# Merging the two groups' expert passes into one pinned pipeline, with the second bias read in place and the returns spread through its steps

A Trainium2 kernel in Tile, reviewed for correctness before it was run.

## The reference

~~~python
import numpy as np
import jax
import jax.numpy as jnp
def _softmax(x, axis=-1):
    return jax.nn.softmax(x, axis=axis)
def _gelu(x):
    return jax.nn.gelu(x, approximate=True)
def _silu(x):
    return jax.nn.silu(x)
def _sigmoid(x):
    return jax.nn.sigmoid(x)
def _layernorm(x, axis=-1, eps=1e-05):
    m = jnp.mean(x, axis=axis, keepdims=True)
    v = jnp.var(x, axis=axis, keepdims=True)
    return (x - m) / jnp.sqrt(v + eps)
def _scatter_add(tgt, idx, src, axis=0):
    return tgt.at[idx].add(src)
def _segment_sum(src, seg, n):
    return jax.ops.segment_sum(src, seg, n)
kernel_name = 'mk_macaron_d1_jaxref_r8_32f7de'
def setup_inputs(seed: int=0):
    np.random.seed(seed)
    _w = jnp.asarray
    def _L0_attn_setup():
        import jax, jax.numpy as jnp
        import numpy as np
        B, T, C = (2, 256, 128)
        NH = 16
        HD = C // NH
        def build_alibi_bias(n_head, max_len):
            slopes = jnp.arange(1, n_head + 1, dtype=jnp.float32) / n_head
            ar = jnp.arange(max_len, dtype=jnp.float32)
            return slopes[:, None, None] * (ar[None, None, :] - ar[None, :, None])
        key = jax.random.key(seed)
        ks = jax.random.split(key, 7)
        s = 0.02
        return {'x': jax.random.normal(ks[0], (B, T, C), dtype=jnp.float32), 'q_w': jax.random.normal(ks[1], (C, C), dtype=jnp.float32) * s, 'q_b': jnp.zeros((C,), dtype=jnp.float32), 'kv_w': jax.random.normal(ks[2], (C, 2 * C), dtype=jnp.float32) * s, 'kv_b': jnp.zeros((2 * C,), dtype=jnp.float32), 'o_w': jax.random.normal(ks[3], (C, C), dtype=jnp.float32) * s, 'o_b': jnp.zeros((C,), dtype=jnp.float32)}
    _L0_attn_in = _L0_attn_setup()
    def _L0_ffn_setup():
        import jax, jax.numpy as jnp
        import numpy as np
        from jax.scipy.linalg import expm
        B, S, D, E, K, NROT = (2, 256, 128, 8, 2, 3)
        EPS = 1e-05
        def _gelu(x):
            return jax.nn.gelu(x, approximate=False)
        def _forward(x, ln_gamma, ln_beta, abel_w, abel_b, moe_gate_w, moe_gate_b, ew1, eb1, ew2, eb2, gens, gc_w, gc_b):
            residual = x
            mu = jnp.mean(x, axis=-1, keepdims=True)
            var = jnp.mean((x - mu) ** 2, axis=-1, keepdims=True)
            xn = (x - mu) * jax.lax.rsqrt(var + EPS) * ln_gamma + ln_beta
            abel_out = _gelu(xn @ abel_w + abel_b)
            logits = xn @ moe_gate_w + moe_gate_b
            topw, topi = jax.lax.top_k(logits, K)
            topw = jax.nn.softmax(topw, axis=-1)
            w_dense = jnp.sum(jax.nn.one_hot(topi, E, dtype=xn.dtype) * topw[..., None], axis=-2)
            h = _gelu(jnp.einsum('bsd,edh->ebsh', xn, ew1) + eb1[:, None, None, :])
            eo = jnp.einsum('ebsh,ehd->ebsd', h, ew2) + eb2[:, None, None, :]
            moe_out = jnp.einsum('ebsd,bse->bsd', eo, w_dense)
            for i in range(NROT):
                moe_out = moe_out @ expm(gens[i])
            combined = jnp.concatenate([abel_out, moe_out], axis=-1)
            gate = jax.nn.sigmoid(combined @ gc_w + gc_b)
            mixed = abel_out * (1.0 - gate) + moe_out * gate
            return residual + mixed
        key = jax.random.key(seed)
        ks = jax.random.split(key, 16)
        sc = 0.02
        x = jax.random.normal(ks[0], (B, S, D), jnp.float32)
        ln_gamma = 1.0 + sc * jax.random.normal(ks[1], (D,), jnp.float32)
        ln_beta = sc * jax.random.normal(ks[2], (D,), jnp.float32)
        abel_w = sc * jax.random.normal(ks[3], (D, D), jnp.float32)
        abel_b = sc * jax.random.normal(ks[4], (D,), jnp.float32)
        moe_gate_w = sc * jax.random.normal(ks[5], (D, E), jnp.float32)
        moe_gate_b = sc * jax.random.normal(ks[6], (E,), jnp.float32)
        ew1 = sc * jax.random.normal(ks[7], (E, D, 2 * D), jnp.float32)
        eb1 = sc * jax.random.normal(ks[8], (E, 2 * D), jnp.float32)
        ew2 = sc * jax.random.normal(ks[9], (E, 2 * D, D), jnp.float32)
        eb2 = sc * jax.random.normal(ks[10], (E, D), jnp.float32)
        g = sc * jax.random.normal(ks[11], (NROT, D, D), jnp.float32)
        gens = 0.5 * (g - jnp.swapaxes(g, -1, -2))
        gc_w = sc * jax.random.normal(ks[12], (2 * D, 1), jnp.float32)
        gc_b = sc * jax.random.normal(ks[13], (1,), jnp.float32)
        return dict(x=x, ln_gamma=ln_gamma, ln_beta=ln_beta, abel_w=abel_w, abel_b=abel_b, moe_gate_w=moe_gate_w, moe_gate_b=moe_gate_b, ew1=ew1, eb1=eb1, ew2=ew2, eb2=eb2, gens=gens, gc_w=gc_w, gc_b=gc_b)
    _L0_ffn_in = _L0_ffn_setup()
    _d = {'L0_attn_x': _L0_attn_in['x'], 'L0_attn_q_w': _L0_attn_in['q_w'], 'L0_attn_q_b': _L0_attn_in['q_b'], 'L0_attn_kv_w': _L0_attn_in['kv_w'], 'L0_attn_kv_b': _L0_attn_in['kv_b'], 'L0_attn_o_w': _L0_attn_in['o_w'], 'L0_attn_o_b': _L0_attn_in['o_b'], 'L0_ffn_ln_gamma': _L0_ffn_in['ln_gamma'], 'L0_ffn_ln_beta': _L0_ffn_in['ln_beta'], 'L0_ffn_abel_w': _L0_ffn_in['abel_w'], 'L0_ffn_abel_b': _L0_ffn_in['abel_b'], 'L0_ffn_moe_gate_w': _L0_ffn_in['moe_gate_w'], 'L0_ffn_moe_gate_b': _L0_ffn_in['moe_gate_b'], 'L0_ffn_ew1': _L0_ffn_in['ew1'], 'L0_ffn_eb1': _L0_ffn_in['eb1'], 'L0_ffn_ew2': _L0_ffn_in['ew2'], 'L0_ffn_eb2': _L0_ffn_in['eb2'], 'L0_ffn_gens': _L0_ffn_in['gens'], 'L0_ffn_gc_w': _L0_ffn_in['gc_w'], 'L0_ffn_gc_b': _L0_ffn_in['gc_b']}
    _x0 = _d['L0_attn_x']
    _d['L0_attn_x'] = jax.random.normal(jax.random.fold_in(jax.random.key(seed), 1), (8, 512, 128), dtype=_x0.dtype)
    del _x0
    return _d
def reference(L0_attn_x, L0_attn_q_w, L0_attn_q_b, L0_attn_kv_w, L0_attn_kv_b, L0_attn_o_w, L0_attn_o_b, L0_ffn_ln_gamma, L0_ffn_ln_beta, L0_ffn_abel_w, L0_ffn_abel_b, L0_ffn_moe_gate_w, L0_ffn_moe_gate_b, L0_ffn_ew1, L0_ffn_eb1, L0_ffn_ew2, L0_ffn_eb2, L0_ffn_gens, L0_ffn_gc_w, L0_ffn_gc_b):
    def _L0_attn_ref(x, q_w, q_b, kv_w, kv_b, o_w, o_b):
        import jax, jax.numpy as jnp
        import numpy as np
        B, T, C = (2, 256, 128)
        NH = 16
        HD = C // NH
        def build_alibi_bias(n_head, max_len):
            slopes = jnp.arange(1, n_head + 1, dtype=jnp.float32) / n_head
            ar = jnp.arange(max_len, dtype=jnp.float32)
            return slopes[:, None, None] * (ar[None, None, :] - ar[None, :, None])
        Bx, Tx, Cx = x.shape
        q = (x @ q_w + q_b).reshape(Bx, Tx, NH, HD).transpose(0, 2, 1, 3)
        kv = (x @ kv_w + kv_b).reshape(Bx, Tx, 2, NH, HD).transpose(2, 0, 3, 1, 4)
        k, v = (kv[0], kv[1])
        att = jnp.einsum('bhqd,bhkd->bhqk', q, k) * (1.0 / np.sqrt(HD))
        att = att + build_alibi_bias(NH, Tx)[None]
        causal = jnp.tril(jnp.ones((Tx, Tx), dtype=bool))
        att = jnp.where(causal[None, None], att, -jnp.inf)
        att = jax.nn.softmax(att, axis=-1)
        y = jnp.einsum('bhqk,bhkd->bhqd', att, v)
        y = y.transpose(0, 2, 1, 3).reshape(Bx, Tx, Cx)
        return y @ o_w + o_b
    def _L0_ffn_ref(x, ln_gamma, ln_beta, abel_w, abel_b, moe_gate_w, moe_gate_b, ew1, eb1, ew2, eb2, gens, gc_w, gc_b):
        import jax, jax.numpy as jnp
        import numpy as np
        from jax.scipy.linalg import expm
        B, S, D, E, K, NROT = (2, 256, 128, 8, 2, 3)
        EPS = 1e-05
        def _gelu(x):
            return jax.nn.gelu(x, approximate=False)
        def _forward(x, ln_gamma, ln_beta, abel_w, abel_b, moe_gate_w, moe_gate_b, ew1, eb1, ew2, eb2, gens, gc_w, gc_b):
            residual = x
            mu = jnp.mean(x, axis=-1, keepdims=True)
            var = jnp.mean((x - mu) ** 2, axis=-1, keepdims=True)
            xn = (x - mu) * jax.lax.rsqrt(var + EPS) * ln_gamma + ln_beta
            abel_out = _gelu(xn @ abel_w + abel_b)
            logits = xn @ moe_gate_w + moe_gate_b
            topw, topi = jax.lax.top_k(logits, K)
            topw = jax.nn.softmax(topw, axis=-1)
            w_dense = jnp.sum(jax.nn.one_hot(topi, E, dtype=xn.dtype) * topw[..., None], axis=-2)
            h = _gelu(jnp.einsum('bsd,edh->ebsh', xn, ew1) + eb1[:, None, None, :])
            eo = jnp.einsum('ebsh,ehd->ebsd', h, ew2) + eb2[:, None, None, :]
            moe_out = jnp.einsum('ebsd,bse->bsd', eo, w_dense)
            for i in range(NROT):
                moe_out = moe_out @ expm(gens[i])
            combined = jnp.concatenate([abel_out, moe_out], axis=-1)
            gate = jax.nn.sigmoid(combined @ gc_w + gc_b)
            mixed = abel_out * (1.0 - gate) + moe_out * gate
            return residual + mixed
        return _forward(x, ln_gamma, ln_beta, abel_w, abel_b, moe_gate_w, moe_gate_b, ew1, eb1, ew2, eb2, gens, gc_w, gc_b)
    x = L0_attn_x
    x = x + 0.5 * _L0_ffn_ref(_layernorm(x, axis=-1), L0_ffn_ln_gamma, L0_ffn_ln_beta, L0_ffn_abel_w, L0_ffn_abel_b, L0_ffn_moe_gate_w, L0_ffn_moe_gate_b, L0_ffn_ew1, L0_ffn_eb1, L0_ffn_ew2, L0_ffn_eb2, L0_ffn_gens, L0_ffn_gc_w, L0_ffn_gc_b)
    x = x + _L0_attn_ref(_layernorm(x, axis=-1), L0_attn_q_w, L0_attn_q_b, L0_attn_kv_w, L0_attn_kv_b, L0_attn_o_w, L0_attn_o_b)
    x = x + 0.5 * _L0_ffn_ref(_layernorm(x, axis=-1), L0_ffn_ln_gamma, L0_ffn_ln_beta, L0_ffn_abel_w, L0_ffn_abel_b, L0_ffn_moe_gate_w, L0_ffn_moe_gate_b, L0_ffn_ew1, L0_ffn_eb1, L0_ffn_ew2, L0_ffn_eb2, L0_ffn_gens, L0_ffn_gc_w, L0_ffn_gc_b)
    return x
_drawn_inputs = setup_inputs
def setup_inputs(seed=0):
    import zlib
    import numpy as np
    out = dict(_drawn_inputs(seed))
    spreads = {'L0_attn_q_b': (0.0, 0.8), 'L0_attn_kv_b': (0.0, 0.529), 'L0_attn_o_b': (0.0, 0.1)}
    factors = {'L0_attn_q_w': 8.0,
     'L0_attn_kv_w': 3.245,
     'L0_ffn_ln_gamma': 8.0,
     'L0_ffn_ln_beta': 8.0,
     'L0_ffn_abel_b': 8.0,
     'L0_ffn_moe_gate_w': 7.639,
     'L0_ffn_moe_gate_b': 8.0,
     'L0_ffn_ew1': 7.527,
     'L0_ffn_eb1': 8.0,
     'L0_ffn_ew2': 7.393,
     'L0_ffn_eb2': 8.0,
     'L0_ffn_gens': 8.0,
     'L0_ffn_gc_w': 8.0}
    for name, (base, spread) in spreads.items():
        noise = np.random.default_rng([zlib.crc32(name.encode()), seed]).standard_normal(out[name].shape)
        drawn = base * np.exp(spread * noise) if base else spread * noise
        out[name] = jnp.asarray(drawn.astype(out[name].dtype))
    for name, factor in factors.items():
        out[name] = (out[name] * factor).astype(out[name].dtype)
    return out
~~~

## The kernel before

This version passed the check below.

Parts that the change does not touch are left out, as marked.

~~~python
from contextlib import ExitStack
import concourse.bass as bass
import concourse.tile as tile
from concourse import mybir
from concourse.masks import make_identity
from concourse._compat import with_exitstack
F32 = mybir.dt.float32
I32 = mybir.dt.int32
AF = mybir.ActivationFunctionType
ALU = mybir.AluOpType
AX = mybir.AxisListType
PSUM = bass.MemoryType.PSUM
DRAM = bass.MemoryType.DRAM
P = 128
NB, S = 8, 512
TT = S // P
NH, HD = 16, 8
NG, GH = 4, 4
NE = 8
NHH = 2
NROT = 3
EPS = 1e-5
NEG = -1.0e30
SQUARINGS = 20
GROUP = 4
SLOTS, CHUNKS = 256, 2
TILES = (2 * GROUP * S + NE * (SLOTS - 1)) // SLOTS
AHEAD = 4
MAXT = GROUP * S // SLOTS
PO = P + 1
E_B1, E_W2 = NHH * P, NHH * P + NHH
E_B2 = E_W2 + NHH * PO
RECORD = E_B2 + PO
R_KEY, R_QUERY, R_MAX, R_STEP = 8, 9, 10, 16
C_GAMMA, C_BETA, C_ABEL, C_GCA, C_GCM = 0, 1, 2, 3, 4
C_QB, C_KB, C_EB1, N_COLS = 5, 9, 13, 29
W_GATE, W_VB, W_OB, W_GCB, N_ROWS = 0, 8, 136, 264, 265
# ... lines 38 to 57 left out
):
    nc = tc.nc
    V, A, G, T = nc.vector, nc.scalar, nc.gpsimd, nc.tensor
    const = ctx.enter_context(tc.tile_pool(name="const", bufs=1))
    stat = ctx.enter_context(tc.tile_pool(name="stat", bufs=2))
    work = ctx.enter_context(tc.tile_pool(name="work", bufs=2))
    slots = ctx.enter_context(tc.tile_pool(name="slots", bufs=1, space=DRAM))
    passing = ExitStack()
    early = passing.enter_context(tc.tile_pool(name="early", bufs=1))
    xs = [const.tile([P, TT, P], F32, name=f"x{b}", tag=f"x{b}") for b in range(NB)]
    def load_x(b):
        nc.sync.dma_start(out=xs[b], in_=x[b].rearrange("(t p) d -> p t d", p=P))
    def load(shape, src, name):
        t = const.tile(shape, F32, name=name, tag=name)
        nc.sync.dma_start(out=t, in_=src)
        return t
    def load_early(shape, src, name):
        t = early.tile(shape, F32, name=name, tag=name)
# ... lines 76 to 84 left out
    xd = [slots.tile([TILES * SLOTS, P], F32, name=f"xd{g}", tag=f"xd{g}") for g in range(2)]
    yd = [slots.tile([TILES * SLOTS, PO], F32, name=f"yd{g}", tag=f"yd{g}") for g in range(2)]
    blank = early.tile([P, P], F32, name="blank", tag="blank")
# ... lines 88 to 99 left out
    rec = const.tile([P, NE, RECORD], F32, name="rec", tag="rec")
# ... lines 101 to 106 left out
    ident = const.tile([P, P], F32, name="ident", tag="ident")
    make_identity(nc, ident)
    eps_c = const.tile([P, 1], F32, name="eps_c", tag="eps_c")
    G.memset(eps_c, EPS)
    eps2_c = const.tile([P, 1], F32, name="eps2_c", tag="eps2_c")
    G.memset(eps2_c, EPS * EPS)
    eye2 = early.tile([P, 2, P], F32, name="eye2", tag="eye2")
    for i in range(2):
        G.tensor_copy(eye2[:, i, :], ident)
    mask_q = const.tile([P, S], F32, name="mask_q", tag="mask_q")
# ... lines 117 to 121 left out
    half_gcb = const.tile([P, 1], F32, name="half_gcb", tag="half_gcb")
    V.tensor_scalar(half_gcb, rw[:, W_GCB : W_GCB + 1], 0.5, None, ALU.mult)
    ones = const.tile([P, P], F32, name="ones", tag="ones")
    G.memset(ones, 1.0)
    less = const.tile([P, P], F32, name="less", tag="less")
# ... lines 127 to 131 left out
    full = const.tile([P, TILES], F32, name="full", tag="full")
# ... lines 133 to 136 left out
    before_e = const.tile([P, NE, NE], F32, name="before_e", tag="before_e")
# ... lines 138 to 142 left out
    pin = tc.keep_in_program_order
    def mm(*args, **kw):
        pin(T.matmul(*args, **kw))
    def tp(*args):
        pin(T.transpose(*args))
    rotx = const.tile([P, PO], F32, name="rotx", tag="rotx")
    def rotation_steps(psum):
        def pair(name, bufs=1):
            return early.tile([P, 2, P], F32, name=name, tag=name.split("_")[0], bufs=bufs)
        def product(left, right, name):
            pp = psum.tile([P, 2, P], F32, name=name, tag="misc")
# ... lines 154 to 159 left out
        for i in each:
            V.tensor_scalar(b[i][:, 0, :], gn[:, i, :], 0.5**SQUARINGS, None, ALU.mult)
            pt = psum.tile([P, 2, P], F32, name=f"rt{i}", tag="misc")
# ... lines 163 to 194 left out
        acc = early.tile([P, PO], F32, name="ra0", tag="ra0")
        pg = psum.tile([P, PO], F32, name="rg", tag="misc")
# ... lines 197 to 199 left out
        for i in range(NROT - 2, -1, -1):
            pp = psum.tile([P, PO], F32, name=f"rr{i}", tag="misc")
            mm(pp, turn[i][:, 1, :], acc, start=True, stop=True)
            acc = rotx if i == 0 else early.tile([P, PO], F32, name=f"ra{i}", tag=f"ra{i}")
            V.tensor_copy(acc, pp)
            yield
    w2T = early.tile([P, NE * NHH, P], F32, name="w2T", tag="w2T")
    e2T = early.tile([P, NE], F32, name="e2T", tag="e2T")
    def records_before(psum):
# ... lines 209 to 211 left out
        pe = psum.tile([P, NE], F32, name="pe2", tag="misc")
# ... lines 213 to 215 left out
        for k in range(0, NE * NHH, 4):
            pt = psum.tile([P, 4, P], F32, name=f"pw2_{k}", tag="misc")
# ... lines 218 to 221 left out
    def records_after(psum):
        for e in range(NE):
            pp = psum.tile([P, 3, PO], F32, name=f"pr2_{e}", tag="misc")
# ... lines 225 to 229 left out
    xTs = [const.tile([P, S], F32, name=f"xT{b}", tag=f"xT{b}") for b in range(NB)]
    made, xhs_f = {}, {}
    def f_stats(n, bs):
        name = f"{n}_{bs[0]}"
        w = len(bs) * TT
        st = stat.tile([P, w, 6], F32, name=f"st{name}", tag=f"st{w}")
        mv = stat.tile([P, w, 2], F32, name=f"mv{name}", tag=f"mv{w}")
        rs = stat.tile([P, 2, w], F32, name=f"rs{name}", tag=f"rs{w}")
        nm = stat.tile([P, w], F32, name=f"nm{name}", tag=f"nm{w}")
        cf = stat.tile([P, 2, w], F32, name=f"cf{name}", tag=f"cf{w}")
# ... lines 240 to 252 left out
    def f_norm(n, b):
        rs, nm, cf, j = made[n, b]
        xh = work.tile([P, TT, P], F32, name=f"xh{n}_{b}", tag="xh", bufs=NB)
# ... lines 256 to 273 left out
    def f_turn(n, b, psum):
        pt = psum.tile([P, TT, P], F32, name=f"pt{n}_{b}", tag="misc")
# ... lines 276 to 281 left out
    NT = GROUP * TT
    logits, sorts, sent = {}, {}, {}
    def f_logits(n, b, psum):
        g, i = divmod(b, GROUP)
        if i == 0:
            logits[n, g] = stat.tile([P, NT, NE], F32, name=f"lg{n}_{g}", tag="lg")
        pl = psum.tile([P, TT, NE], F32, name=f"pl{n}_{b}", tag="misc")
# ... lines 289 to 294 left out
    def f_sort(n, g, psum):
        def r3(name):
            return stat.tile([P, NT, NE], F32, name=f"{name}{n}_{g}", tag=name, bufs=1)
        def r2(name):
            return stat.tile([P, NT], F32, name=f"{name}{n}_{g}", tag=name, bufs=1)
        def wide(ap):
            return ap.unsqueeze(2).to_broadcast([P, NT, NE])
        rank_b = rk.unsqueeze(1).to_broadcast([P, NT, NE])
        lg = logits[n, g]
        def pick(lg, k):
            top, hot, first = r2(f"top{k}"), r3(f"hot{k}"), r2(f"first{k}")
            V.tensor_reduce(top, lg, AX.X, ALU.max)
            V.tensor_tensor(hot, lg, wide(top), ALU.is_equal)
            V.tensor_tensor(hot, hot, rank_b, ALU.mult)
            V.tensor_reduce(first, hot, AX.X, ALU.max)
            V.tensor_tensor(hot, hot, wide(first), ALU.is_equal)
            return top, hot
        top1, hot1 = pick(lg, 1)
        rest = r3("rest")
        V.scalar_tensor_tensor(rest, hot1, -3.0e38, lg, ALU.mult, ALU.add)
        top2, hot2 = pick(rest, 2)
        sums = [
            stat.tile([P, NT, NE], F32, name=f"sum{n}_{g}_{i}", tag=f"sum{i}", bufs=1)
# ... lines 318 to 328 left out
        pc = psum.tile([P, NT + 1, NE], F32, name=f"pc{n}_{g}", tag="misc")
        flat = pc[:, 0:NT, :].rearrange("p t e -> p (t e)")
        mm(pc[:, NT, :], ones, upto[:, NT - 1, :], start=True, stop=True)
        mm(flat, ones, upto.rearrange("p t e -> p (t e)"), start=True, stop=False)
        mm(flat, less, both.rearrange("p t e -> p (t e)"), start=False, stop=True)
        some = stat.tile([P, NE, MAXT], F32, name=f"some{n}_{g}", tag="some", bufs=1)
        tiles = stat.tile([P, NE], F32, name=f"tiles{n}_{g}", tag="tiles", bufs=1)
        prior = stat.tile([P, NE, NE], F32, name=f"prior{n}_{g}", tag="prior", bufs=1)
        base = stat.tile([P, NE], F32, name=f"base{n}_{g}", tag="base", bufs=1)
        V.tensor_tensor(
            some, pc[:, NT, :].unsqueeze(2).to_broadcast([P, NE, MAXT]),
            full[:, 0:MAXT].unsqueeze(1).to_broadcast([P, NE, MAXT]), ALU.is_gt,
        )
        V.tensor_reduce(tiles, some, AX.X, ALU.add)
        V.tensor_tensor(
            prior, tiles.unsqueeze(1).to_broadcast([P, NE, NE]), before_e, ALU.mult
        )
        V.tensor_reduce(base, prior, AX.X, ALU.add)
        place = r3("place")
        V.tensor_tensor(
            place, pc[:, 0:NT, :], base.unsqueeze(1).to_broadcast([P, NT, NE]), ALU.add
        )
        at = stat.tile([P, 2, NT], F32, name=f"at{n}_{g}", tag="at", bufs=1)
        for k, hot in enumerate((hot1, hot2)):
            V.tensor_tensor(rest, hot, place, ALU.mult)
            V.tensor_reduce(at[:, k, :], rest, AX.X, ALU.add)
        to = stat.tile([P, 2, NT], I32, name=f"to{n}_{g}", tag="to")
        V.tensor_copy(to, at)
        ends = stat.tile([P, NE], F32, name=f"ends{n}_{g}", tag="ends", bufs=1)
        V.scalar_tensor_tensor(ends, tiles, float(SLOTS), base, ALU.mult, ALU.add)
        over = stat.tile([1, TILES, NE], F32, name=f"over{n}_{g}", tag="over", bufs=1)
        who = stat.tile([1, TILES], F32, name=f"who{n}_{g}", tag="who", bufs=1)
        whose = stat.tile([1, TILES], I32, name=f"whose{n}_{g}", tag="whose")
        V.tensor_tensor(
            over, full[0:1, :].unsqueeze(2).to_broadcast([1, TILES, NE]),
            ends[0:1, :].unsqueeze(1).to_broadcast([1, TILES, NE]), ALU.is_ge,
        )
        V.tensor_reduce(who, over, AX.X, ALU.add)
        V.tensor_scalar(whose, who, float(NE - 1), None, ALU.min)
        d = r2("d")
        wts = stat.tile([P, 2, NT], F32, name=f"wts{n}_{g}", tag="wts")
        V.tensor_sub(d, top1, top2)
        A.activation(d, d, AF.Tanh, scale=0.5)
        V.tensor_scalar(wts[:, 0, :], d, 0.5, 0.5, ALU.mult, ALU.add)
        V.tensor_scalar(wts[:, 1, :], d, -0.5, 0.5, ALU.mult, ALU.add)
        sorts[n, g] = (to, whose, wts)
    def f_send(n, b, t):
        g, i = divmod(b, GROUP)
        to, key = sorts[n, g][0], f"send{n}_{g}"
        for k in range(2):
            j = i * TT + t
            d = G.indirect_dma_start(
                out=xd[g], out_offset=bass.IndirectOffsetOnAxis(to[:, k, j : j + 1], 0),
                in_=xhs_f[n, b][:, t, :], in_offset=None,
            )
            pin(d)
            tc.declare_no_dep(d.ins, group=key, reason="rows of different pairs")
            tc.add_to_no_dep_group(key, d.ins)
            sent.setdefault((n, g), []).append(d.ins.name)
    beside = {}
    def f_beside(n, b, ps_h, ps_m, sb):
        ab = ps_h.tile([P, S], F32, name=f"ab{n}_{b}", tag="misc" if ps_h is ps_m else "hid")
        mm(ab, aw, xTs[b], start=True, stop=True)
        aT = sb.tile([P, S], F32, name=f"aT{n}_{b}", tag="aT")
        A.activation(aT, ab, AF.Gelu, bias=cs[:, C_ABEL : C_ABEL + 1])
        yield
        pa = ps_m.tile([P, TT, P], F32, name=f"pa{n}_{b}", tag="misc")
        for t in range(TT):
# ... lines 397 to 399 left out
        pz = ps_m.tile([P, TT], F32, name=f"pz{n}_{b}", tag="misc")
        for t in range(TT):
            mm(
                pz[:, t : t + 1], aT[:, t * P : (t + 1) * P], cs[:, C_GCA : C_GCA + 1],
                start=True, stop=True,
            )
        z = stat.tile([P, TT], F32, name=f"z{n}_{b}", tag="z", bufs=NB)
        V.tensor_copy(z, pz)
        V.scalar_tensor_tensor(xs[b], a, 0.5, xs[b], ALU.mult, ALU.add)
        beside[b] = (a, z)
    def f_experts(n, g, pools, tasks):
        whose = sorts[n, g][1]
        got, key = {}, f"back{n}_{g}"
        def fetch(t):
            e = nc.sync.value_load(whose[0:1, t : t + 1], min_val=0, max_val=NE - 1)
            r = pools["sb"].tile([P, RECORD], F32, name=f"r{n}_{g}_{t}", tag="record", bufs=AHEAD + 1)
            nc.sync.dma_start(out=r, in_=rec[:, bass.ds(e, 1), :].rearrange("p o c -> p (o c)"))
            xr = pools["sb"].tile([P, CHUNKS, P], F32, name=f"xr{n}_{g}_{t}", tag="xr", bufs=AHEAD + 1)
            d = nc.sync.dma_start(
                out=xr,
                in_=xd[g][t * SLOTS : (t + 1) * SLOTS, :].rearrange("(c p) d -> p c d", p=P),
            )
            for name in sent[n, g]:
                tc.add_manual_dep(
                    d.ins, name,
                    mybir.DependencyInfo(mybir.DependencyClass.Sync, mybir.DependencyReason.DATA),
                    reason="sorted rows",
                )
            got[t] = [r, xr]
        def turn(t):
            r, xr = got[t]
            pt = pools["misc"].tile([P, CHUNKS, P], F32, name=f"px{n}_{g}_{t}", tag="misc")
            for c in range(CHUNKS):
                tp(pt[:, c, :], xr[:, c, :], ident)
            xT = pools["sb"].tile([P, SLOTS], F32, name=f"xs{n}_{g}_{t}", tag="xsT", bufs=3)
            V.tensor_scalar(
                xT, pt.rearrange("p c q -> p (c q)"),
                cs[:, C_GAMMA : C_GAMMA + 1], cs[:, C_BETA : C_BETA + 1], ALU.mult, ALU.add,
            )
            got[t].append(xT)
        def first(t, c):
            r, xT = got[t][0], got[t][2]
            if c == 0:
                got[t].append(
                    pools["sb"].tile([P, NHH, SLOTS], F32, name=f"hs{n}_{g}_{t}", tag="hs", bufs=3)
                )
            ph = pools["hid"].tile([P, S], F32, name=f"ph{n}_{g}_{t}_{c}", tag="hid")
            mm(ph[:, :SLOTS], r[:, c * P : (c + 1) * P], xT, start=True, stop=True)
            A.activation(
                got[t][3][:, c, :], ph[:, :SLOTS], AF.Gelu, bias=r[:, E_B1 + c : E_B1 + c + 1]
            )
        def second(t):
            r, hs = got[t][0], got[t][3]
            po = pools["out"].tile([P, CHUNKS, PO], F32, name=f"po{n}_{g}_{t}", tag="out")
            for c in range(CHUNKS):
                for k in range(NHH):
                    mm(
                        po[:, c, :], hs[:, k, c * P : (c + 1) * P],
                        r[:, E_W2 + k * PO : E_W2 + (k + 1) * PO],
                        start=(k == 0), stop=(k == NHH - 1),
                    )
            y = pools["sb"].tile([P, CHUNKS, PO], F32, name=f"y{n}_{g}_{t}", tag="y", bufs=3)
            V.tensor_tensor(
                y, po, r[:, E_B2:RECORD].unsqueeze(1).to_broadcast([P, CHUNKS, PO]), ALU.add
            )
            nc.sync.dma_start(
                out=yd[g][t * SLOTS : (t + 1) * SLOTS, :].rearrange("(c p) d -> p c d", p=P),
                in_=y,
            )
            del got[t]
        for t in range(AHEAD):
            fetch(t)
        for s in range(TILES + 3):
            if s + AHEAD < TILES:
                fetch(s + AHEAD)
            if s < TILES:
                turn(s)
            if 0 <= s - 1 < TILES:
                first(s - 1, 0)
                first(s - 1, 1)
            if 0 <= s - 3 < TILES:
                second(s - 3)
            for f, *args in tasks.pop(s, ()):
                f(*args)
        assert not tasks
    back = {}
    def f_fetch(n, b, t, pool, bufs):
        g, i = divmod(b, GROUP)
        to = sorts[n, g][0]
        if t == 0:
            back[b] = [
                pool.tile([P, TT, PO], F32, name=f"ye{n}_{b}_{k}", tag=f"ye{k}", bufs=bufs)
                for k in range(2)
            ]
        for k in range(2):
            j = i * TT + t
            pin(G.indirect_dma_start(
                out=back[b][k][:, t, :], out_offset=None, in_=yd[g],
                in_offset=bass.IndirectOffsetOnAxis(to[:, k, j : j + 1], 0),
            ))
    def f_mix(n, b, last):
        g, i = divmod(b, GROUP)
        wts = sorts[n, g][2]
        a, z = beside[b]
        ys = back[b]
        js = slice(i * TT, (i + 1) * TT)
        m = ys[0]
        for k in range(2):
            V.tensor_tensor(
                ys[k], ys[k], wts[:, k, js].unsqueeze(2).to_broadcast([P, TT, PO]), ALU.mult
            )
        V.tensor_add(m, m, ys[1])
        gt = stat.tile([P, TT], F32, name=f"gt{n}_{b}", tag="gt")
        V.tensor_add(gt, z, m[:, :, P])
        A.activation(gt, gt, AF.Tanh, bias=half_gcb, scale=0.5)
        V.tensor_scalar(gt, gt, 0.25, 0.25, ALU.mult, ALU.add)
        V.tensor_sub(a, m[:, :, 0:P], a)
        for t in range(TT):
            V.scalar_tensor_tensor(
                xs[b][:, t, :], a[:, t, :], gt[:, t : t + 1], xs[b][:, t, :], ALU.mult, ALU.add
            )
        if last:
            nc.sync.dma_start(out=out[b].rearrange("(t p) d -> p t d", p=P), in_=xs[b])
    def f_first(between):
        with ExitStack() as ph:
            psum = ph.enter_context(tc.tile_pool(name="fps", bufs=8, space=PSUM))
            rot = rotation_steps(psum)
            rb = records_before(psum)
            def go(k):
                for _ in range(k):
                    next(rot, None)
            def route(b):
                f_norm(0, b)
                f_turn(0, b, psum)
                f_logits(0, b, psum)
            groups = [tuple(range(g * GROUP, (g + 1) * GROUP)) for g in range(2)]
            go(1)
            f_stats(0, groups[0])
            go(2)
            for b in groups[0]:
                route(b)
            go(1)
            f_sort(0, 0, psum)
            for b in groups[0]:
                for t in range(TT):
                    f_send(0, b, t)
            for b in groups[0]:
                f_half(0, b)
            go(1)
            f_stats(0, groups[1])
            go(1)
            for b in groups[1]:
                route(b)
                go(1)
            f_sort(0, 1, psum)
            for b in groups[1]:
                for t in range(TT):
                    f_send(0, b, t)
            for b in groups[1]:
                f_half(0, b)
            go(1)
            for b in range(NB):
                next(rb, None)
                for _ in f_beside(0, b, psum, psum, early):
                    go(1)
                go(1)
            for _ in rot:
                pass
            for _ in rb:
                pass
            records_after(psum)
        passing.close()
        with ExitStack() as ph:
            pools = f_pools(0, ph)
            f_experts(0, 0, pools, {})
            for b in groups[0]:
                for t in range(TT):
                    f_fetch(0, b, t, work, 1)
                f_mix(0, b, False)
            f_experts(0, 1, pools, between(pools["misc"]))
    def f_pools(n, ph):
        pools = {
            k: ph.enter_context(tc.tile_pool(name=f"f{n}{k}", bufs=i, space=PSUM))
            for k, i in (("misc", 2), ("hid", 4), ("out", 2))
        }
        pools["sb"] = ph.enter_context(tc.tile_pool(name=f"f{n}sb", bufs=2))
        return pools
    def f_second():
        with ExitStack() as ph:
            pools = f_pools(1, ph)
            n, b = 1, NB - 1
            sides = {b: f_beside(n, b, pools["hid"], pools["misc"], pools["sb"]) for b in range(NB)}
            def side(b):
                next(sides[b], None)
            tasks = {
                0: [(f_norm, n, b)],
                1: [(f_turn, n, b, pools["misc"])],
                2: [(f_logits, n, b, pools["misc"])],
                3: [(f_sort, n, 1, pools["misc"])],
                4: [(f_send, n, i, t) for i in range(GROUP, NB) for t in range(TT)],
                5: [(f_half, n, b)],
            }
            for i in range(NB):
                tasks.setdefault(5 + 2 * i, []).append((side, i))
                tasks.setdefault(6 + 2 * i, []).append((side, i))
            f_stats(n, (b,))
            f_experts(n, 0, pools, tasks)
            for b in range(GROUP):
                for t in range(TT):
                    f_fetch(n, b, t, pools["sb"], 2)
                f_mix(n, b, True)
            f_experts(n, 1, pools, {})
            for b in range(GROUP, NB):
                for t in range(TT):
                    f_fetch(n, b, t, pools["sb"], 2)
                f_mix(n, b, True)
    qs = [const.tile([P, NG, S], F32, name=f"qs{i}", tag=f"qs{i}") for i in range(2)]
    ks = [const.tile([P, NG, S], F32, name=f"ks{i}", tag=f"ks{i}") for i in range(2)]
    qk_b = const.tile([P, 2], F32, name="qk_b", tag="qk_b")
    qk_c = const.tile([P, 2, P], F32, name="qk_c", tag="qk_c")
    zrow = early.tile([GH * NG, S], F32, name="zrow", tag="zrow")
    mrow = early.tile([NG, S], F32, name="mrow", tag="mrow")
    steps_q = early.tile([32, S], F32, name="steps_q", tag="steps_q")
    steps_k = early.tile([32, S], F32, name="steps_k", tag="steps_k")
    zeros = slots.tile([GH, NG, S], F32, name="zeros", tag="zeros")
    def constants():
        G.memset(zrow, 0.0)
        G.memset(mrow, -1.0)
        nc.sync.dma_start(out=zeros.rearrange("j g s -> (j g) s"), in_=zrow)
        G.memset(steps_q, 1.0)
        G.affine_select(
# ... lines 631 to 642 left out
        for i in range(2):
            nc.sync.dma_start(
                out=qs[i], in_=alibi_q.unsqueeze(1).to_broadcast([P, NG, S])
            )
            nc.sync.dma_start(out=ks[i], in_=alibi_k)
            for j in range(GH):
                r = slice(32 * j + R_STEP, 32 * j + 32)
                for to, steps in ((qs[i], steps_q), (ks[i], steps_k)):
                    nc.sync.dma_start(
                        out=to[r, :, :],
                        in_=steps[R_STEP:32, :].unsqueeze(1).to_broadcast([32 - R_STEP, NG, S]),
                    )
                m = 32 * j + R_MAX
                nc.sync.dma_start(out=ks[i][m : m + 1, :, :], in_=mrow)
        for g in range(NG):
            for j in range(GH):
                h = g * GH + j
                nc.sync.dma_start(
                    out=qk_b[h * HD : (h + 1) * HD, :],
                    in_=cols[32 * j : 32 * j + HD, C_QB : C_QB + 2 * NG]
                    .rearrange("d (s g) -> d s g", s=2)[:, :, g],
                )
        scale = HD**-0.5
        V.tensor_scalar(qk_b[:, 0:1], qk_b[:, 0:1], scale, None, ALU.mult)
        for side in range(2):
            for g in range(NG):
                V.tensor_scalar(
                    qk_c[:, side, g * 32 : (g + 1) * 32].rearrange("p (j d) -> p j d", d=HD),
                    qkw[:, side, g, :].rearrange("p (j r) -> p j r", r=32)[:, :, 0:HD],
                    scale if side == 0 else 1.0, None, ALU.mult,
                )
    vas = [const.tile([P, TT, NH, 32], F32, name=f"va{i}", tag=f"va{i}") for i in range(2)]
# ... lines 675 to 678 left out
    def statistics(bs, name):
        w = len(bs) * TT
        st = stat.tile([P, w, 6], F32, name=f"cst{name}", tag=f"cst{name}", bufs=1)
        mv = stat.tile([P, w, 2], F32, name=f"cmv{name}", tag=f"cmv{name}", bufs=1)
        rs = stat.tile([P, w], F32, name=f"crs{name}", tag=f"crs{name}", bufs=1)
        nm = stat.tile([P, w], F32, name=f"cnm{name}", tag=f"cnm{name}", bufs=1)
        for i, b in enumerate(bs):
            for t in range(TT):
                V.bn_stats(st[:, i * TT + t, :], xs[b][:, t, :])
        for t in range(w):
            V.bn_aggr(mv[:, t, :], st[:, t, :])
        A.activation(rs, mv[:, :, 1], AF.Sqrt, bias=eps_c)
        V.reciprocal(rs, rs)
        V.scalar_tensor_tensor(nm, mv[:, :, 0], -1.0, rs, ALU.mult, ALU.mult)
        for i, b in enumerate(bs):
            norms[b] = (rs, nm, i * TT)
    def normalise(b):
        rs, nm, j = norms[b]
        xh = work.tile([P, TT, P], F32, name=f"ah{b}", tag="ah")
        for t in range(TT):
            k = slice(j + t, j + t + 1)
            A.activation(
                xh[:, t, :], xs[b][:, t, :], AF.Identity, bias=nm[:, k], scale=rs[:, k]
            )
        pin(G.tensor_tensor(
            xs[b], xs[b],
            rw[:, W_OB : W_OB + P].unsqueeze(1).to_broadcast([P, TT, P]), ALU.add,
        ))
        xhs[b] = xh
    def turn(b, ps_x):
        pt = ps_x.tile([P, TT, P], F32, name=f"apt{b}", tag="misc")
        for t in range(TT):
            tp(pt[:, t, :], xhs[b][:, t, :], ident)
        hT = work.tile([P, S], F32, name=f"hT{b}", tag="hT")
        A.copy(hT, pt.rearrange("p t q -> p (t q)"))
        hTs[b] = hT
    def spread(b, side, ps_x):
        pp = ps_x.tile([P, S], F32, name=f"pp{b}_{side}", tag="misc")
        mm(pp, qk_c[:, side, :], hTs[b], start=True, stop=True)
        t = work.tile([P, S], F32, name=f"qk{b}_{side}", tag="qk")
        A.activation(t, pp, AF.Identity, bias=qk_b[:, side : side + 1])
        d = slots.tile([P, S], F32, name=f"qkd{b}_{side}", tag=f"qkd{side}", bufs=2)
        nc.sync.dma_start(out=d, in_=t)
        to = (qs, ks)[side][b % 2]
        for j in range(GH):
# ... lines 724 to 731 left out
    def values(b, ps_x):
        va = vas[b % 2]
        pv = ps_x.tile([P, TT, P], F32, name=f"pv{b}", tag="misc")
# ... lines 735 to 745 left out
    def attention():
        with ExitStack() as ph:
            once = ph.enter_context(tc.tile_pool(name="aonce", bufs=1))
            two = ph.enter_context(tc.tile_pool(name="atwo", bufs=2))
            prob = ph.enter_context(tc.tile_pool(name="aprob", bufs=2))
            ps_a = ph.enter_context(tc.tile_pool(name="apsa", bufs=3, space=PSUM))
            ps_b = ph.enter_context(tc.tile_pool(name="apsb", bufs=3, space=PSUM))
            ps_x = ph.enter_context(tc.tile_pool(name="apsx", bufs=2, space=PSUM))
            junk = once.tile([P, S], F32, name="junk", tag="junk")
            yss, mxs, prs, pys = {}, {}, {}, {}
            PACKS_A = ((0, 1), (2,), (3,))
            PACKS_B = ((0,), (1,), (2, 3))
            FILLS = 3 * GH
            LAG = FILLS + 8
            UNITS = NB * NG
            def fill_a(u, f):
                b, g = divmod(u, NG)
                pack, j = PACKS_A[f // GH], f % GH
                if f == 0:
                    mxs[u] = two.tile([P, GH, TT], F32, name=f"mx{u}", tag="mx")
                q, k, r = qs[b % 2], ks[b % 2], slice(32 * j, 32 * j + 32)
                sa = ps_a.tile([P, S], F32, name=f"sa{u}_{f}", tag="sa")
# ... lines 768 to 782 left out
            def maxima(u):
                b, g = divmod(u, NG)
                pm = ps_x.tile([GH * TT, P], F32, name=f"pm{u}", tag="misc")
                tp(pm, mxs[u].rearrange("p j i -> p (j i)"), ident)
                t = two.tile([GH * TT, P], F32, name=f"mr{u}", tag="mr")
# ... lines 788 to 794 left out
            def fill_b(u, f):
# ... lines 796 to 799 left out
                if f % GH == 0:
                    prs[u, p] = prob.tile([P, GH, width], F32, name=f"pr{u}_{p}", tag=f"pr{p}")
                pr = prs[u, p]
                q, k, r = qs[b % 2], ks[b % 2], slice(32 * j, 32 * j + 32)
                sb = ps_b.tile([P, S], F32, name=f"sb{u}_{f}", tag="sb")
                at = 0
                for kt in pack:
                    n = S - kt * P
                    mm(
                        sb[:, at : at + n], k[r, g, kt * P : (kt + 1) * P], q[r, g, kt * P :],
                        start=True, stop=True,
                    )
                    at += n
                A.activation(pr[:, j, :], sb[:, :width], AF.Exp)
                if f % GH == GH - 1:
                    at = 0
                    for kt in pack:
                        pin(G.affine_select(
                            out=pr[:, :, at : at + P], in_=pr[:, :, at : at + P],
                            pattern=[[0, GH], [1, P]], compare_op=ALU.is_ge, fill=0.0,
# ... lines 820 to 822 left out
            def weigh(u, p):
                b, g = divmod(u, NG)
                if p == 0:
                    pys[u] = ps_x.tile([P, S], F32, name=f"py{u}", tag="misc")
# ... lines 827 to 835 left out
            def leave(u):
                yT = two.tile([P, S], F32, name=f"yT{u}", tag="yT")
                A.copy(yT, pys[u])
                pys[u] = yT
            def divide(u):
                b, g = divmod(u, NG)
                if g == 0:
                    yss[b] = two.tile([P, TT, NH, HD], F32, name=f"ys{b}", tag="ys")
                pt = ps_x.tile([P, TT, GH, 32], F32, name=f"pyt{u}", tag="misc")
                for t in range(TT):
                    tp(
                        pt[:, t, :, :].rearrange("p j r -> p (j r)"),
                        pys[u][:, t * P : (t + 1) * P], ident,
                    )
                rc = two.tile([P, TT, GH], F32, name=f"rc{u}", tag="rc")
                V.reciprocal(rc, pt[:, :, :, HD])
                V.tensor_tensor(
                    yss[b][:, :, g * GH : (g + 1) * GH, :], pt[:, :, :, 0:HD],
                    rc.unsqueeze(3).to_broadcast([P, TT, GH, HD]), ALU.mult,
                )
            yos = {}
            def turn_back(b):
                pt = ps_x.tile([P, TT, P], F32, name=f"pyT{b}", tag="misc")
                for t in range(TT):
                    tp(pt[:, t, :], yss[b][:, t, :, :].rearrange("p h d -> p (h d)"), ident)
                yT = two.tile([P, TT, P], F32, name=f"yo{b}", tag="yo")
                A.copy(yT, pt)
                yos[b] = yT
            def project(b):
                po = ps_x.tile([P, TT, P], F32, name=f"apo{b}", tag="misc")
                for t in range(TT):
                    mm(po[:, t, :], yos[b][:, t, :], ow, start=True, stop=True)
                V.tensor_add(xs[b], xs[b], po)
            todo = {}
            def at(slot, f, *args):
                todo.setdefault(slot, []).append((f, args))
            def before(b, slot):
                at(slot, normalise, b)
                at(slot + 4, turn, b, ps_x)
                at(slot + 8, spread, b, 0, ps_x)
                at(slot + 10, spread, b, 1, ps_x)
                at(slot + 16, values, b, ps_x)
            for k in range(GROUP * TT):
                b, t = GROUP + k // TT, k % TT
                at(2 + 3 * k, f_fetch, 0, b, t, work, 1)
                if t == TT - 1:
                    at(4 + 3 * k, f_mix, 0, b, False)
            before(1, NG * FILLS - 27)
            at(60, statistics, tuple(range(2, NB)), "q")
            for b in range(2, NB):
                before(b, b * NG * FILLS - 29)
            for u in range(UNITS):
# ... lines 888 to 895 left out
                if u % NG == NG - 1:
# ... lines 897 to 905 left out
                    at(done + 22, f_logits, 1, b, ps_x)
                    if b == GROUP - 1:
                        at(done + 24, f_sort, 1, 0, ps_x)
                        for k in range(GROUP * TT):
                            at(done + 28 + 3 * k, f_send, 1, *divmod(k, TT))
            for s in range(max(todo) + 1):
                if 0 <= s < UNITS * FILLS:
                    fill_a(*divmod(s, FILLS))
                if 0 <= s - LAG < UNITS * FILLS:
                    fill_b(*divmod(s - LAG, FILLS))
                for f, args in todo.get(s, ()):
                    f(*args)
    def between(psum):
        return {
            10: [(statistics, (0,), "o"), (normalise, 0)],
            13: [(turn, 0, psum)],
            15: [(spread, 0, 0, psum)],
            16: [(spread, 0, 1, psum)],
            18: [(values, 0, psum)],
            20: [(statistics, (1,), "p")],
        }
    constants()
    f_first(between)
    attention()
    f_second()
def kernel(**inputs):
    import numpy as _np
    import concourse.bacc as _bacc
    import concourse.tile as _tile
    from concourse import mybir as _mybir
    from concourse.bass_utils import run_bass_kernel_spmd as _run
    i = {k.removeprefix("L0_"): _np.asarray(v) for k, v in inputs.items()}
# ... lines 938 to 944 left out
    cols = _np.concatenate(
        [
            i["ffn_ln_gamma"][:, None],
            i["ffn_ln_beta"][:, None],
            i["ffn_abel_b"][:, None],
            i["ffn_gc_w"][:P],
            i["ffn_gc_w"][P:],
            qk_b.reshape(P, 2 * NG),
            i["ffn_eb1"].reshape(NE * NHH, P).T,
        ],
        axis=1,
# ... lines 956 to 964 left out
    alibi_k = _np.zeros((GH, 32, NG, S), f32)
    alibi_k[:, R_KEY] = slope[:, :, None] * at
    alibi_k[:, R_QUERY] = -slope[:, :, None]
    alibi_k[:, R_MAX] = 1.0
    rank = _np.arange(NE, 0, -1, dtype=f32)
# ... lines 970 to 985 left out
    }
    nc = _bacc.Bacc("TRN2", target_bir_lowering=False, num_devices=1)
    arrays, args = {}, []
    for name, a in given.items():
        a = _np.ascontiguousarray(a)
        arrays[f"in_{name}_dram"] = a
        args.append(
            nc.dram_tensor(
# ... lines 994 to 996 left out
    args.append(
        nc.dram_tensor("out_0_dram", (NB, S, P), _mybir.dt.float32, kind="ExternalOutput").ap()
    )
    with _tile.TileContext(nc) as tc:
        tile_macaron(tc, *args)
    r = _run(nc, [arrays], core_ids=[0])
    return r.results[0]["out_0_dram"]
~~~

## The change

The expert stage handled its two groups of 23 tiles in separate passes, and the pipeline drained between them. The new version runs all 46 tiles through one software pipeline. It gathers and mixes group 0's results as tasks while group 1's tiles are still in work. The per-tile record copy shrinks to the two weight blocks and the first bias, and the Vector engine reads the second bias straight from `rec` through its own register. Vector and sync instructions are pinned to program order so that register lifetimes and queue order stay predictable.

~~~diff
--- before.py
+++ after.py
@@ -406,83 +406,95 @@
         z = stat.tile([P, TT], F32, name=f"z{n}_{b}", tag="z", bufs=NB)
         V.tensor_copy(z, pz)
         V.scalar_tensor_tensor(xs[b], a, 0.5, xs[b], ALU.mult, ALU.add)
         beside[b] = (a, z)
-    def f_experts(n, g, pools, tasks):
-        whose = sorts[n, g][1]
-        got, key = {}, f"back{n}_{g}"
-        def fetch(t):
-            e = nc.sync.value_load(whose[0:1, t : t + 1], min_val=0, max_val=NE - 1)
-            r = pools["sb"].tile([P, RECORD], F32, name=f"r{n}_{g}_{t}", tag="record", bufs=AHEAD + 1)
-            nc.sync.dma_start(out=r, in_=rec[:, bass.ds(e, 1), :].rearrange("p o c -> p (o c)"))
-            xr = pools["sb"].tile([P, CHUNKS, P], F32, name=f"xr{n}_{g}_{t}", tag="xr", bufs=AHEAD + 1)
+    def f_experts(n, pools, tasks):
+        tiles = [(g, t) for g in range(2) for t in range(TILES)]
+        got = {}
+        def expert(t, engine):
+            g, t = tiles[t]
+            loads, (e,) = nc.values_load_multi_w_load_instructions(
+                sorts[n, g][1][0:1, t : t + 1], engines=[engine], min_val=0, max_val=NE - 1,
+                skip_runtime_bounds_check_because="a count of experts, at most NE - 1 by a minimum",
+            )
+            for i in loads:
+                pin(i)
+            return rec[:, bass.ds(e, 1), :].rearrange("p o c -> p (o c)")
+        def fetch(s):
+            g, t = tiles[s]
+            r = pools["sb"].tile([P, E_B2], F32, name=f"r{n}_{s}", tag="record", bufs=AHEAD + 4)
+            pin(nc.sync.dma_start(out=r, in_=expert(s, mybir.EngineType.SP)[:, 0:E_B2]))
+            xr = pools["sb"].tile([P, CHUNKS, P], F32, name=f"xr{n}_{s}", tag="xr", bufs=AHEAD + 1)
             d = nc.sync.dma_start(
                 out=xr,
                 in_=xd[g][t * SLOTS : (t + 1) * SLOTS, :].rearrange("(c p) d -> p c d", p=P),
             )
+            pin(d)
             for name in sent[n, g]:
                 tc.add_manual_dep(
                     d.ins, name,
                     mybir.DependencyInfo(mybir.DependencyClass.Sync, mybir.DependencyReason.DATA),
                     reason="sorted rows",
                 )
-            got[t] = [r, xr]
-        def turn(t):
-            r, xr = got[t]
-            pt = pools["misc"].tile([P, CHUNKS, P], F32, name=f"px{n}_{g}_{t}", tag="misc")
+            got[s] = [r, xr]
+        def turn(s):
+            r, xr = got[s]
+            pt = pools["misc"].tile([P, CHUNKS, P], F32, name=f"px{n}_{s}", tag="misc")
             for c in range(CHUNKS):
                 tp(pt[:, c, :], xr[:, c, :], ident)
-            xT = pools["sb"].tile([P, SLOTS], F32, name=f"xs{n}_{g}_{t}", tag="xsT", bufs=3)
-            V.tensor_scalar(
+            xT = pools["sb"].tile([P, SLOTS], F32, name=f"xs{n}_{s}", tag="xsT", bufs=3)
+            pin(V.tensor_scalar(
                 xT, pt.rearrange("p c q -> p (c q)"),
                 cs[:, C_GAMMA : C_GAMMA + 1], cs[:, C_BETA : C_BETA + 1], ALU.mult, ALU.add,
-            )
-            got[t].append(xT)
-        def first(t, c):
-            r, xT = got[t][0], got[t][2]
+            ))
+            got[s].append(xT)
+        def first(s, c):
+            r, xT = got[s][0], got[s][2]
             if c == 0:
-                got[t].append(
-                    pools["sb"].tile([P, NHH, SLOTS], F32, name=f"hs{n}_{g}_{t}", tag="hs", bufs=3)
+                got[s].append(
+                    pools["sb"].tile([P, NHH, SLOTS], F32, name=f"hs{n}_{s}", tag="hs", bufs=3)
                 )
-            ph = pools["hid"].tile([P, S], F32, name=f"ph{n}_{g}_{t}_{c}", tag="hid")
+            ph = pools["hid"].tile([P, S], F32, name=f"ph{n}_{s}_{c}", tag="hid")
             mm(ph[:, :SLOTS], r[:, c * P : (c + 1) * P], xT, start=True, stop=True)
             A.activation(
-                got[t][3][:, c, :], ph[:, :SLOTS], AF.Gelu, bias=r[:, E_B1 + c : E_B1 + c + 1]
+                got[s][3][:, c, :], ph[:, :SLOTS], AF.Gelu, bias=r[:, E_B1 + c : E_B1 + c + 1]
             )
-        def second(t):
-            r, hs = got[t][0], got[t][3]
-            po = pools["out"].tile([P, CHUNKS, PO], F32, name=f"po{n}_{g}_{t}", tag="out")
+        def second(s):
+            g, t = tiles[s]
+            r, hs = got[s][0], got[s][3]
+            po = pools["out"].tile([P, CHUNKS, PO], F32, name=f"po{n}_{s}", tag="out")
             for c in range(CHUNKS):
                 for k in range(NHH):
                     mm(
                         po[:, c, :], hs[:, k, c * P : (c + 1) * P],
                         r[:, E_W2 + k * PO : E_W2 + (k + 1) * PO],
                         start=(k == 0), stop=(k == NHH - 1),
                     )
-            y = pools["sb"].tile([P, CHUNKS, PO], F32, name=f"y{n}_{g}_{t}", tag="y", bufs=3)
-            V.tensor_tensor(
-                y, po, r[:, E_B2:RECORD].unsqueeze(1).to_broadcast([P, CHUNKS, PO]), ALU.add
-            )
-            nc.sync.dma_start(
+            y = pools["sb"].tile([P, CHUNKS, PO], F32, name=f"y{n}_{s}", tag="y", bufs=3)
+            b2 = expert(s, mybir.EngineType.DVE)[:, E_B2:RECORD]
+            pin(V.tensor_tensor(y, po, b2.unsqueeze(1).to_broadcast([P, CHUNKS, PO]), ALU.add))
+            pin(nc.sync.dma_start(
                 out=yd[g][t * SLOTS : (t + 1) * SLOTS, :].rearrange("(c p) d -> p c d", p=P),
                 in_=y,
-            )
-            del got[t]
-        for t in range(AHEAD):
-            fetch(t)
-        for s in range(TILES + 3):
-            if s + AHEAD < TILES:
+            ))
+            del got[s]
+        for s in range(AHEAD):
+            fetch(s)
+        for s in range(len(tiles) + 3):
+            if s + AHEAD < len(tiles):
                 fetch(s + AHEAD)
-            if s < TILES:
+            if s < len(tiles):
                 turn(s)
-            if 0 <= s - 1 < TILES:
+            if 0 <= s - 1 < len(tiles):
                 first(s - 1, 0)
                 first(s - 1, 1)
-            if 0 <= s - 3 < TILES:
+            if 0 <= s - 3 < len(tiles):
                 second(s - 3)
             for f, *args in tasks.pop(s, ()):
                 f(*args)
-        assert not tasks
+        for s in sorted(tasks):
+            for f, *args in tasks[s]:
+                f(*args)
     back = {}
     def f_fetch(n, b, t, pool, bufs):
         g, i = divmod(b, GROUP)
         to = sorts[n, g][0]
@@ -496,31 +508,43 @@
             pin(G.indirect_dma_start(
                 out=back[b][k][:, t, :], out_offset=None, in_=yd[g],
                 in_offset=bass.IndirectOffsetOnAxis(to[:, k, j : j + 1], 0),
             ))
+    def f_bring(n, b, pool, bufs):
+        for t in range(TT):
+            f_fetch(n, b, t, pool, bufs)
     def f_mix(n, b, last):
+        for _ in f_parts(n, b, last):
+            pass
+    parts = {}
+    def f_part(n, b, last):
+        next(parts.setdefault((n, b), f_parts(n, b, last)), None)
+    def f_parts(n, b, last):
+        keep = (lambda i: i) if n == 0 and b >= GROUP else pin
         g, i = divmod(b, GROUP)
         wts = sorts[n, g][2]
         a, z = beside[b]
         ys = back[b]
         js = slice(i * TT, (i + 1) * TT)
         m = ys[0]
         for k in range(2):
-            V.tensor_tensor(
+            keep(V.tensor_tensor(
                 ys[k], ys[k], wts[:, k, js].unsqueeze(2).to_broadcast([P, TT, PO]), ALU.mult
-            )
-        V.tensor_add(m, m, ys[1])
+            ))
+        keep(V.tensor_add(m, m, ys[1]))
         gt = stat.tile([P, TT], F32, name=f"gt{n}_{b}", tag="gt")
-        V.tensor_add(gt, z, m[:, :, P])
+        keep(V.tensor_add(gt, z, m[:, :, P]))
         A.activation(gt, gt, AF.Tanh, bias=half_gcb, scale=0.5)
-        V.tensor_scalar(gt, gt, 0.25, 0.25, ALU.mult, ALU.add)
-        V.tensor_sub(a, m[:, :, 0:P], a)
-        for t in range(TT):
-            V.scalar_tensor_tensor(
+        keep(V.tensor_sub(a, m[:, :, 0:P], a))
+        yield
+        keep(V.tensor_scalar(gt, gt, 0.25, 0.25, ALU.mult, ALU.add))
+        for t in range(TT):
+            keep(V.scalar_tensor_tensor(
                 xs[b][:, t, :], a[:, t, :], gt[:, t : t + 1], xs[b][:, t, :], ALU.mult, ALU.add
-            )
+            ))
         if last:
-            nc.sync.dma_start(out=out[b].rearrange("(t p) d -> p t d", p=P), in_=xs[b])
+            keep(nc.sync.dma_start(out=out[b].rearrange("(t p) d -> p t d", p=P), in_=xs[b]))
+        yield
     def f_first(between):
         with ExitStack() as ph:
             psum = ph.enter_context(tc.tile_pool(name="fps", bufs=8, space=PSUM))
             rot = rotation_steps(psum)
@@ -570,21 +594,27 @@
             records_after(psum)
         passing.close()
         with ExitStack() as ph:
             pools = f_pools(0, ph)
-            f_experts(0, 0, pools, {})
-            for b in groups[0]:
-                for t in range(TT):
-                    f_fetch(0, b, t, work, 1)
-                f_mix(0, b, False)
-            f_experts(0, 1, pools, between(pools["misc"]))
+            tasks = between(pools["misc"])
+            returns(0, pools["sb"], tasks)
+            f_experts(0, pools, tasks)
     def f_pools(n, ph):
         pools = {
             k: ph.enter_context(tc.tile_pool(name=f"f{n}{k}", bufs=i, space=PSUM))
             for k, i in (("misc", 2), ("hid", 4), ("out", 2))
         }
         pools["sb"] = ph.enter_context(tc.tile_pool(name=f"f{n}sb", bufs=2))
         return pools
+    DONE = TILES + 2
+    MIX = [DONE + 9 + 5 * b for b in range(GROUP)]
+    def returns(n, pool, tasks):
+        def at(s, *task):
+            tasks.setdefault(s, []).insert(0, task)
+        for b in range(GROUP):
+            at(DONE if b < 2 else MIX[b - 2] + 1, f_bring, n, b, pool, 2)
+            for i in (0, 1):
+                at(MIX[b] + i, f_part, n, b, n == 1)
     def f_second():
         with ExitStack() as ph:
             pools = f_pools(1, ph)
             n, b = 1, NB - 1
@@ -602,17 +632,12 @@
             for i in range(NB):
                 tasks.setdefault(5 + 2 * i, []).append((side, i))
                 tasks.setdefault(6 + 2 * i, []).append((side, i))
             f_stats(n, (b,))
-            f_experts(n, 0, pools, tasks)
-            for b in range(GROUP):
-                for t in range(TT):
-                    f_fetch(n, b, t, pools["sb"], 2)
-                f_mix(n, b, True)
-            f_experts(n, 1, pools, {})
+            returns(n, pools["sb"], tasks)
+            f_experts(n, pools, tasks)
             for b in range(GROUP, NB):
-                for t in range(TT):
-                    f_fetch(n, b, t, pools["sb"], 2)
+                f_bring(n, b, pools["sb"], 2)
                 f_mix(n, b, True)
     qs = [const.tile([P, NG, S], F32, name=f"qs{i}", tag=f"qs{i}") for i in range(2)]
     ks = [const.tile([P, NG, S], F32, name=f"ks{i}", tag=f"ks{i}") for i in range(2)]
     qk_b = const.tile([P, 2], F32, name="qk_b", tag="qk_b")
@@ -915,15 +940,16 @@
                     fill_b(*divmod(s - LAG, FILLS))
                 for f, args in todo.get(s, ()):
                     f(*args)
     def between(psum):
+        s = MIX[0]
         return {
-            10: [(statistics, (0,), "o"), (normalise, 0)],
-            13: [(turn, 0, psum)],
-            15: [(spread, 0, 0, psum)],
-            16: [(spread, 0, 1, psum)],
-            18: [(values, 0, psum)],
-            20: [(statistics, (1,), "p")],
+            s + 3: [(statistics, (0,), "o"), (normalise, 0)],
+            s + 5: [(turn, 0, psum)],
+            s + 7: [(spread, 0, 0, psum)],
+            s + 8: [(spread, 0, 1, psum)],
+            s + 10: [(values, 0, psum)],
+            s + 12: [(statistics, (1,), "p")],
         }
     constants()
     f_first(between)
     attention()
~~~

## The check

The check is the build for the chip, then a run in the instruction-level simulator with its race detector on. The run must end, and the outputs must be finite and agree with the reference within bounds. The ways it can end:

A. it passes
B. a data race: two accesses to the same memory (SBUF, PSUM or DRAM) that nothing orders, a PSUM bank conflict among them
C. a semaphore race: a wait that different increments can meet, or an increment or clear that is not ordered with a wait and can change what the wait sees
D. deadlock or hang: instructions wait on each other for ever, whether the build finds the cycle, the simulator stops, or the run times out
E. NaN or inf turns up in an output or on the way
F. wrong values: finite, but they differ from the reference by more than the check allows
G. a read of memory that was never written or still holds another tile's data, or an access out of bounds
H. the build refuses the kernel: no space, an operand or instruction that the hardware rules do not allow, or a check of the builder such as low-precision accumulation
I. the chip stops the program with an error

## The review, before the run

**Constants.** `TILES` = 6136 // 256 = 23, so `tiles` has 46 entries and the loop runs s = 0..48. `DONE` = 25 and `MIX` = [34, 39, 44, 49]. Tasks left at 49 and 50 run in `for s in sorted(tasks)`, still inside the pool scope.

**Slots behind the pinned sync queue.** This is the first place to suspect a deadlock. At step s the queue holds `fetch(s+4)` and then the store of `y(s-3)`.
- `record`: tiles s-3..s+4 are live, exactly the 8 of `bufs=AHEAD + 4`. The slot wanted by s+4 was freed by `second(s-4)` at step s-1. The old count of 5 would not have held here.
- `xr`: s..s+4 are live, 5 slots, and s-1 was freed at step s-1.
- `hs`: s-3..s-1 are live, 3 slots.
- `xsT`: 2 of 3 are live.
- `y`: the new `y(s-3)` waits for the store of `y(s-6)`, queued at step s-3. The fetches ahead of that store wait only on still earlier steps.

No wait points forward in program order.

**Return path.** `second(22)` runs at step 25, before that step's tasks, so every write of `yd[0]` is traced before `f_bring`. Groups use separate `yd` tiles, so group 1 stores do not meet group 0 gathers. `insert(0, task)` yields `bring(1)` before `bring(0)`; this delays the first mix but is legal. `bring(2)` at 35 wants a third `ye` slot. Batch 0 finishes with `ys` in its first part at 34, so a slot is free. Waiting for batch 1's slot instead would block only GpSimd, and Vector's `part(1)` at 39 needs nothing from `bring(2)`. `bring(3)` at 40 follows `part(1)` at 39.

**Split mix.** `f_parts` has two yields and is called at `MIX[b]` and `MIX[b] + 1`, so both halves run. Moving `tensor_sub(a, ...)` ahead of the `gt` scaling changes no value. `gt` has two slots and the parts never nest.

**Consumers.** Batch 0's statistics move to step 37, after `part(0)` ends at 35. Batch 1's are at 46, after 40. Batches 2 and 3 finish at 45 and 50, before the statistics at attention slot 60. In the second pass the sides finish at step 20, before the first mix.

**Second group fetch.** `fetch(23)` is issued at step 19. In the second pass `sorts[1, 1]` exists from step 3 and `sent[1, 1]` from step 4, so the manual dependencies cover all sends. The double slots of `to`, `whose` and `wts` hold both groups; the prior pass has released its tiles by then.

**Second bias in place.** `E_B2:RECORD` is 516..645, 129 columns, matching `PO`. The shortened `r` still covers the first bias at 256..257 and W2 at 258..515. `rec` is complete before the experts and never rewritten. One operand is in PSUM and one in SBUF, within the limit of one PSUM tensor input in the Trainium skill's "PSUM — Partial Sum Buffer". `whose` is capped at `NE - 1`, so skipping the runtime check leaves no out-of-range index.

**Space.** PSUM stays at 2 + 4 + 2 = 8 banks. The first expert pool is about 42 KB per partition: records 16.5, `ye` 8.3 and the rest. The second is about 46 KB with `aT`. The attention pools, about 56 KB over the same permanent pools, already fit.

**Numerics.** The same operations run on the same operands, so no tolerance question is new.

**Least trusted place.** `expert(s, mybir.EngineType.DVE)`: a register load on the Vector sequencer from a tile that Vector wrote, a register-addressed broadcast operand, and `pin(i)` on the returned loads. It relies on builder support not visible here. The sort writes `whose` well before the first such load, and pinning keeps each load close to its use, so register pressure stays low.

Chances: A 82%, B 3%, C 1%, D 5%, E 1%, F 2%, G 1%, H 4%, I 1%.

Forecast: A

## The result

The version passed the check. It also gave the right result on a Trainium2 chip.

## Why

The run passed, and the chip gave the right result. No variant with a part left out is shown, so the slips below are reasoned from the code and were not run.

**Record slots.** At step s the code traces `fetch(s + AHEAD)` before `second(s - 3)`. Tiles s-3 to s+4 are then live, which is eight. `bufs=AHEAD + 4` is eight, and the slot wanted was last read by `second(s - 4)` one step earlier. The pinned fetch therefore waits only on work that precedes it in code order.

**Store slots.** `y` has three slots. The add for tile s-3 needs the store of tile s-6, which was put on the pinned sync queue at step s-3. No fetch ahead of that store waits on later work.

**Return gathers.** `DONE` is 25. In step 25 the loop runs `second(22)` before `tasks.pop(s, ())`. All stores into `yd[0]` are thus traced before `f_bring`, so the tracked dependency points from store to gather. With `DONE` one smaller, the store of tile 22 would be traced after the first gathers. Tile would then order that store behind them, and rows routed to tile 22 would come back old or unwritten (not run).

**The moved consumers.** `between` now starts from `s = MIX[0]`, which is 34. Batch 0 finishes its second part at step 35, and its statistics are traced at 37. Batch 1 finishes at 40, and its statistics are at 46. Had the keys stayed at 10 to 20, statistics would be traced before the mix. Trace order would make that a legal schedule of the wrong computation, with finite wrong values and no race (not run).

**The split mix.** `keep(V.tensor_sub(a, m[:, :, 0:P], a))` now stands before the first `yield`. Every read of `ys` lies in the first part, and the second reads only `a`, `gt` and `xs[b]`. Batch 0's gather slots are free after step 34, before `bring(2)` at 35. If batch 2 instead gets batch 1's slot, GpSimd waits for Vector's part at 39. The pinned add of `normalise` at step 37 would wait behind it. Nothing shown ahead of that Vector part needs the add, so no cycle follows.

The tail loop `for s in sorted(tasks)` runs steps 49 and 50, where batch 3 is mixed. Without it, batch 3 would miss its return in both passes (not run).

**Two groups in one index.** `tiles[s]` gives `(g, t)`. The rows of `xd` and `yd` and the column of `whose` all use the local `t`, while names and `got` use s. `fetch(23)` comes at step 19. In the second pass `f_sort` for group 1 is at step 3 and all its sends are at step 4. The loop `for name in sent[n, g]` therefore sees a complete list.

**Bias in place.** The short record ends at `E_B2`, 516. The last W2 block ends at 258 + 2 × 129 = 516, so nothing still read was cut. Columns 516 to 645 of `rec` are 129 wide, as `PO` is. Both loads of the expert number come from the same `expert(s, ...)`, so weights and bias take their index from the same element of `whose`.

**Not settled.** The printed code does not show how `keep_in_program_order` relates instructions on different engines, nor how the builder orders the Vector register load after Vector's write of `whose`. The pass shows that both worked here. It does not show which of the pins or extra slots were needed.

## On a chip

A simulator pass leaves open whether the Vector register load followed by the register-addressed read of `rec` meets the same timing and ordering on the chip; no page or line shown says how closely the simulator models it. The reported chip run gave the right result, which closes the question for that run and rests on the result alone.

## The review in hindsight

The forecast was right. Two steps decided it. One was the count of eight live records against `bufs=AHEAD + 4` on a pinned sync queue. The other was the placing of each task after its producer in trace order: gathers after `second(22)`, statistics after both parts of the mix.

One statement went further than the code. "The old count of 5 would not have held here" is not shown. With five slots, `fetch(s + 4)` would wait for `second(s - 1)`, traced later, at step s+2. That step needs fetches up to tile s+2 and the store of `y(s-4)`, all queued earlier on sync. If the pins order each engine by itself, this traces to lost look-ahead and not to a cycle (not run). A cycle would need pins that also order instructions across engines, which the printed lines do not establish.

The remark that a wait for batch 1's slot would "block only GpSimd" holds. The pinned add in `normalise`, which queues behind that gather, is GpSimd work too, and no Vector work shown ahead of batch 1's part needs it.

## What to carry to other kernels

When two pipelined passes become one and a queue is pinned to program order, recount each tag's live tiles at the moment of the new first write, and check that the slot wanted was released by an earlier step. When work moves into tasks keyed by step, write down the step of every producer and consumer. Tile takes each dependency from the order in which the code is traced, so a consumer traced before its producer can give a legal schedule of the wrong computation. Also check that tasks keyed past the last step still run.
